# DLRM tower: ninth one-hot product table, separate PSUM banks and semaphores for products and flips, pair packing shared by the Vector and Scalar engines, a rebuilt job schedule

A Trainium2 kernel in raw Bass, reviewed for correctness before it was run.

## The reference

~~~python
import numpy as np
import jax
import jax.numpy as jnp
def _softmax(x, axis=-1):
    return jax.nn.softmax(x, axis=axis)
def _gelu(x):
    return jax.nn.gelu(x, approximate=True)
def _silu(x):
    return jax.nn.silu(x)
def _sigmoid(x):
    return jax.nn.sigmoid(x)
def _layernorm(x, axis=-1, eps=1e-05):
    m = jnp.mean(x, axis=axis, keepdims=True)
    v = jnp.var(x, axis=axis, keepdims=True)
    return (x - m) / jnp.sqrt(v + eps)
def _scatter_add(tgt, idx, src, axis=0):
    return tgt.at[idx].add(src)
def _segment_sum(src, seg, n):
    return jax.ops.segment_sum(src, seg, n)
kernel_name = 'mk_dlrm_tower_d1_rec_r8_b4df61'
def setup_inputs(seed: int=0):
    np.random.seed(seed)
    _w = jnp.asarray
    def _rec_inputs():
        import jax
        import jax.numpy as jnp
        _tk = jax.random.key(seed)
        ids = jnp.stack([jax.random.randint(jax.random.fold_in(_tk, 200 + f), (512,), 0, v, jnp.int32) for f, v in enumerate([1000, 125000, 1250, 1250, 12500, 1250, 12500, 12500, 12500, 1250, 1250, 1250, 1000, 1000, 12500, 1250, 12500, 12500, 1250, 1250, 12500, 1250, 1000, 1250, 1250, 1250])], axis=1)
        tbl_0 = 0.05 * jax.random.normal(jax.random.fold_in(_tk, 500 + 0), (1000, 128), jnp.float32)
        tbl_1 = 0.05 * jax.random.normal(jax.random.fold_in(_tk, 500 + 1), (125000, 128), jnp.float32)
        tbl_2 = 0.05 * jax.random.normal(jax.random.fold_in(_tk, 500 + 2), (1250, 128), jnp.float32)
        tbl_3 = 0.05 * jax.random.normal(jax.random.fold_in(_tk, 500 + 3), (1250, 128), jnp.float32)
        tbl_4 = 0.05 * jax.random.normal(jax.random.fold_in(_tk, 500 + 4), (12500, 128), jnp.float32)
        tbl_5 = 0.05 * jax.random.normal(jax.random.fold_in(_tk, 500 + 5), (1250, 128), jnp.float32)
        tbl_6 = 0.05 * jax.random.normal(jax.random.fold_in(_tk, 500 + 6), (12500, 128), jnp.float32)
        tbl_7 = 0.05 * jax.random.normal(jax.random.fold_in(_tk, 500 + 7), (12500, 128), jnp.float32)
        tbl_8 = 0.05 * jax.random.normal(jax.random.fold_in(_tk, 500 + 8), (12500, 128), jnp.float32)
        tbl_9 = 0.05 * jax.random.normal(jax.random.fold_in(_tk, 500 + 9), (1250, 128), jnp.float32)
        tbl_10 = 0.05 * jax.random.normal(jax.random.fold_in(_tk, 500 + 10), (1250, 128), jnp.float32)
        tbl_11 = 0.05 * jax.random.normal(jax.random.fold_in(_tk, 500 + 11), (1250, 128), jnp.float32)
        tbl_12 = 0.05 * jax.random.normal(jax.random.fold_in(_tk, 500 + 12), (1000, 128), jnp.float32)
        tbl_13 = 0.05 * jax.random.normal(jax.random.fold_in(_tk, 500 + 13), (1000, 128), jnp.float32)
        tbl_14 = 0.05 * jax.random.normal(jax.random.fold_in(_tk, 500 + 14), (12500, 128), jnp.float32)
        tbl_15 = 0.05 * jax.random.normal(jax.random.fold_in(_tk, 500 + 15), (1250, 128), jnp.float32)
        tbl_16 = 0.05 * jax.random.normal(jax.random.fold_in(_tk, 500 + 16), (12500, 128), jnp.float32)
        tbl_17 = 0.05 * jax.random.normal(jax.random.fold_in(_tk, 500 + 17), (12500, 128), jnp.float32)
        tbl_18 = 0.05 * jax.random.normal(jax.random.fold_in(_tk, 500 + 18), (1250, 128), jnp.float32)
        tbl_19 = 0.05 * jax.random.normal(jax.random.fold_in(_tk, 500 + 19), (1250, 128), jnp.float32)
        tbl_20 = 0.05 * jax.random.normal(jax.random.fold_in(_tk, 500 + 20), (12500, 128), jnp.float32)
        tbl_21 = 0.05 * jax.random.normal(jax.random.fold_in(_tk, 500 + 21), (1250, 128), jnp.float32)
        tbl_22 = 0.05 * jax.random.normal(jax.random.fold_in(_tk, 500 + 22), (1000, 128), jnp.float32)
        tbl_23 = 0.05 * jax.random.normal(jax.random.fold_in(_tk, 500 + 23), (1250, 128), jnp.float32)
        tbl_24 = 0.05 * jax.random.normal(jax.random.fold_in(_tk, 500 + 24), (1250, 128), jnp.float32)
        tbl_25 = 0.05 * jax.random.normal(jax.random.fold_in(_tk, 500 + 25), (1250, 128), jnp.float32)
        _rk = jax.random.fold_in(_tk, 7)
        r_dense_features = -0.000520686 + 1.00062 * jax.random.normal(jax.random.fold_in(_rk, 101), (512, 128), jnp.float32)
        W_top1 = 0.0405887 * jax.random.normal(jax.random.fold_in(_tk, 801), (607, 512), jnp.float32)
        W_top2 = 0.0441942 * jax.random.normal(jax.random.fold_in(_tk, 802), (512, 256), jnp.float32)
        W_top3 = 0.0625 * jax.random.normal(jax.random.fold_in(_tk, 803), (256, 1), jnp.float32)
        b_top1 = jnp.zeros((512,), jnp.float32)
        b_top2 = jnp.zeros((256,), jnp.float32)
        return (r_dense_features, ids, tbl_0, tbl_1, tbl_2, tbl_3, tbl_4, tbl_5, tbl_6, tbl_7, tbl_8, tbl_9, tbl_10, tbl_11, tbl_12, tbl_13, tbl_14, tbl_15, tbl_16, tbl_17, tbl_18, tbl_19, tbl_20, tbl_21, tbl_22, tbl_23, tbl_24, tbl_25, W_top1, b_top1, W_top2, b_top2, W_top3)
    r_dense_features, ids, tbl_0, tbl_1, tbl_2, tbl_3, tbl_4, tbl_5, tbl_6, tbl_7, tbl_8, tbl_9, tbl_10, tbl_11, tbl_12, tbl_13, tbl_14, tbl_15, tbl_16, tbl_17, tbl_18, tbl_19, tbl_20, tbl_21, tbl_22, tbl_23, tbl_24, tbl_25, W_top1, b_top1, W_top2, b_top2, W_top3 = _rec_inputs()
    def _L0_rec_setup():
        import jax, jax.numpy as jnp
        import numpy as np
        B, F, D = (2048, 26, 128)
        key = jax.random.key(seed)
        k1, k2 = jax.random.split(key)
        dense_features = jax.random.normal(k1, (B, D), dtype=jnp.float32)
        sparse_values = jax.random.normal(k2, (B, F, D), dtype=jnp.float32)
        return {'dense_features': dense_features, 'sparse_values': sparse_values}
    _L0_rec_all = _L0_rec_setup()
    _L0_rec_in = {k: v for k, v in _L0_rec_all.items() if k in ()}
    del _L0_rec_all
    return {'r_dense_features': r_dense_features, 'ids': ids, 'tbl_0': tbl_0, 'tbl_1': tbl_1, 'tbl_2': tbl_2, 'tbl_3': tbl_3, 'tbl_4': tbl_4, 'tbl_5': tbl_5, 'tbl_6': tbl_6, 'tbl_7': tbl_7, 'tbl_8': tbl_8, 'tbl_9': tbl_9, 'tbl_10': tbl_10, 'tbl_11': tbl_11, 'tbl_12': tbl_12, 'tbl_13': tbl_13, 'tbl_14': tbl_14, 'tbl_15': tbl_15, 'tbl_16': tbl_16, 'tbl_17': tbl_17, 'tbl_18': tbl_18, 'tbl_19': tbl_19, 'tbl_20': tbl_20, 'tbl_21': tbl_21, 'tbl_22': tbl_22, 'tbl_23': tbl_23, 'tbl_24': tbl_24, 'tbl_25': tbl_25, 'W_top1': W_top1, 'b_top1': b_top1, 'W_top2': W_top2, 'b_top2': b_top2, 'W_top3': W_top3}
def reference(r_dense_features, ids, tbl_0, tbl_1, tbl_2, tbl_3, tbl_4, tbl_5, tbl_6, tbl_7, tbl_8, tbl_9, tbl_10, tbl_11, tbl_12, tbl_13, tbl_14, tbl_15, tbl_16, tbl_17, tbl_18, tbl_19, tbl_20, tbl_21, tbl_22, tbl_23, tbl_24, tbl_25, W_top1, b_top1, W_top2, b_top2, W_top3):
    import jax
    import jax.numpy as jnp
    def _L0_rec_ref(dense_features, sparse_values):
        import jax, jax.numpy as jnp
        import numpy as np
        B, F, D = (2048, 26, 128)
        sd = jnp.einsum('bfd,bd->bf', sparse_values, dense_features)
        ss = jnp.einsum('bfd,bgd->bfg', sparse_values, sparse_values)
        iu, ju = jnp.triu_indices(F, k=1)
        pairs = ss[:, iu, ju]
        return jnp.concatenate([dense_features, sd, pairs], axis=1)
    e = jnp.stack([tbl_0[ids[:, 0]], tbl_1[ids[:, 1]], tbl_2[ids[:, 2]], tbl_3[ids[:, 3]], tbl_4[ids[:, 4]], tbl_5[ids[:, 5]], tbl_6[ids[:, 6]], tbl_7[ids[:, 7]], tbl_8[ids[:, 8]], tbl_9[ids[:, 9]], tbl_10[ids[:, 10]], tbl_11[ids[:, 11]], tbl_12[ids[:, 12]], tbl_13[ids[:, 13]], tbl_14[ids[:, 14]], tbl_15[ids[:, 15]], tbl_16[ids[:, 16]], tbl_17[ids[:, 17]], tbl_18[ids[:, 18]], tbl_19[ids[:, 19]], tbl_20[ids[:, 20]], tbl_21[ids[:, 21]], tbl_22[ids[:, 22]], tbl_23[ids[:, 23]], tbl_24[ids[:, 24]], tbl_25[ids[:, 25]]], axis=1)
    z = _L0_rec_ref(r_dense_features, e)
    z = z.reshape(z.shape[0], -1)
    h = jnp.concatenate([z, r_dense_features], axis=1)
    h = jnp.maximum(h @ W_top1 + b_top1, 0.0)
    h = jnp.maximum(h @ W_top2 + b_top2, 0.0)
    y = h @ W_top3
    return y
_drawn_inputs = setup_inputs
def setup_inputs(seed=0):
    import zlib
    import numpy as np
    out = dict(_drawn_inputs(seed))
    spreads = {'b_top1': (0.0, 0.1), 'b_top2': (0.0, 0.1)}
    factors = {}
    for name, (base, spread) in spreads.items():
        noise = np.random.default_rng([zlib.crc32(name.encode()), seed]).standard_normal(out[name].shape)
        drawn = base * np.exp(spread * noise) if base else spread * noise
        out[name] = jnp.asarray(drawn.astype(out[name].dtype))
    for name, factor in factors.items():
        out[name] = (out[name] * factor).astype(out[name].dtype)
    return out
~~~

## The kernel before

This version passed the check below.

~~~python
import concourse.bass as bass
from concourse import mybir
from contextlib import ExitStack
def dlrm_tower(nc, dense_t, ids, ids_t, tables, w1, b1_t, w2, b2_t, w3_t, out):
    fp32 = mybir.dt.float32
    fp32r = mybir.dt.float32r
    i32 = mybir.dt.int32
    ALU = mybir.AluOpType
    ACT = mybir.ActivationFunctionType
    P = 128
    D, B = dense_t.shape
    F = len(tables)
    N = F + 1
    BLOCK = 32
    SLOT = 28
    TILES = B // P
    H1, H2 = w2.shape
    H1B, H2B = H1 // P, H2 // P
    PAIRS = N * (N - 1) // 2
    KC = 3
    KP = PAIRS // KC
    PAIR0 = [g * (N - 1) - g * (g - 1) // 2 for g in range(N)]
    HALF = BLOCK // 2
    BY_PRODUCT = [f for f in (0, 12, 13, 22, 23, 24, 25, 11) if tables[f].shape[0] <= 10 * P and tables[f].shape[0] % P]
    GATHERED = [f for f in range(F) if f not in BY_PRODUCT]
    GROUP = 4
    GROUPS = [GATHERED[i:i + GROUP] for i in range(0, len(GATHERED), GROUP)]
    NG = len(GROUPS)
    def full(f):
        return tables[f].shape[0] // P
    def half(f):
        return (full(f) + 1) // 2
    def chunks(f):
        return [P] * full(f) + [tables[f].shape[0] % P]
    MAXC = max(len(chunks(f)) for f in BY_PRODUCT)
    SIZES = sorted({tables[f].shape[0] for f in BY_PRODUCT})
    PARTS = 3
    TBUF = 2
    IBUF = 4
    OBUF = 8
    JBUF = 2
    GBUF = 2
    JOBS = []
    flips = [("flip", t, g) for t in range(TILES) for g in range(NG)]
    for n in range(len(BY_PRODUCT)):
        JOBS.append(("product", n, None))
        if n > 0:
            JOBS += [flips.pop(0)]
            if n % 4 == 3:
                JOBS += [flips.pop(0)]
    while flips[0][1] == 0:
        JOBS.append(flips.pop(0))
    GQ = BLOCK
    grams = [[("gram", t, q) for q in range(P // GQ)] for t in range(TILES)]
    JOBS += grams[0]
    for t in range(TILES):
        flip = [flips.pop(0) for _ in range(len(flips)) if flips[0][1] == t + 1]
        JOBS += flip
        if t + 1 < TILES:
            JOBS += grams[t + 1][:-1]
        JOBS.append(("turn", t, None))
        if t + 1 < TILES:
            JOBS += grams[t + 1][-1:]
        JOBS.append(("layer1", t, None))
        JOBS += flips[:1]
        JOBS.append(("layer2", t, None))
        JOBS += flips[1:2]
        JOBS.append(("layer3", t, None))
        flips = flips[2:]
    COLUMN_JOBS = [j for j in JOBS if j[0] in ("product", "flip")]
    def column_jobs_for(t):
        return 1 + max(n for n, j in enumerate(COLUMN_JOBS) if j[0] == "product" or j[1] <= t)
    def runs(group):
        found = []
        for i, f in enumerate(group):
            if found and found[-1][1] + found[-1][2] == f:
                found[-1][2] += 1
            else:
                found.append([i, f, 1])
        return found
    with ExitStack() as ctx:
        def sb(name, shape, dt=fp32):
            return ctx.enter_context(nc.sbuf_tensor(name, shape, dt))
        def ps(name, shape):
            return ctx.enter_context(nc.psum_tensor(name, shape, fp32))
        def sem(name):
            return ctx.enter_context(nc.semaphore(name))
        index = sb("index", [P, TILES, F], i32)
        id_row = sb("id_row", [P, IBUF, B], i32)
        minus_row = {s: sb(f"minus_row_{s}", [P, 2]) for s in SIZES}
        table = sb("table", [P, TBUF, MAXC, D])
        table_hi = sb("table_hi", [P, TBUF, MAXC, D], fp32r)
        table_lo = sb("table_lo", [P, TBUF, MAXC, D], fp32r)
        offset = sb("offset", [P, IBUF, B])
        onehot = sb("onehot", [P, OBUF, B], fp32r)
        gap = sb("gap", [P, B])
        last_onehot = sb("last_onehot", [P, TBUF, B], fp32r)
        rows = sb("rows", [P, TILES, len(GATHERED), D])
        et = sb("et", [P, B, SLOT])
        dense = sb("dense", [P, B])
        ident = sb("ident", [P, P])
        w1d = sb("w1d", [P, 2, H1])
        w1s = sb("w1s", [P, H1])
        w1p = sb("w1p", [KP, KC, H1])
        w2s = sb("w2s", [P, H1B, H2])
        w3s = sb("w3s", [P, H2B])
        b1s = sb("b1s", [P, H1B])
        b2s = sb("b2s", [P, H2B])
        gram_t = sb("gram_t", [P, F, BLOCK])
        pairs = sb("pairs", [P, PAIRS])
        pairs_t = sb("pairs_t", [KP, KC, P])
        h1 = sb("h1", [P, H1B, P])
        h2 = sb("h2", [P, H2B, P])
        y = sb("y", [1, B])
        job_ps = ps("job_ps", [P, JBUF, 512])
        gram_ps = ps("gram_ps", [P, GBUF, 2, 512])
        z_ps = ps("z_ps", [P, 512])
        h_ps = ps("h_ps", [P, 512])
        index_loaded = sem("index_loaded")
        id_row_loaded = [sem(f"id_row_loaded_{n}") for n in range(len(BY_PRODUCT))]
        table_loaded = [[sem(f"table_loaded_{n}_{i}") for i in range(PARTS)] for n in range(len(BY_PRODUCT))]
        dense_loaded = sem("dense_loaded")
        w1d_loaded = sem("w1d_loaded")
        w1p_loaded = sem("w1p_loaded")
        w2_loaded = sem("w2_loaded")
        small_loaded = sem("small_loaded")
        gathered = [[sem(f"gathered_{t}_{g}") for g in range(NG)] for t in range(TILES)]
        ident_zeroed = sem("ident_zeroed")
        ident_ready = sem("ident_ready")
        minus_row_ready = sem("minus_row_ready")
        gram_ps_zeroed = sem("gram_ps_zeroed")
        hi_ready = sem("hi_ready")
        lo_ready = sem("lo_ready")
        dense_placed = sem("dense_placed")
        w1_summed = sem("w1_summed")
        offset_ready = sem("offset_ready")
        gap_ready = sem("gap_ready")
        onehot_ready = sem("onehot_ready")
        last_onehot_ready = sem("last_onehot_ready")
        onehot_used = sem("onehot_used")
        flip_done = sem("flip_done")
        job_drained = sem("job_drained")
        gram_done = sem("gram_done")
        gram_turned = sem("gram_turned")
        pairs_packed = sem("pairs_packed")
        pairs_turned = sem("pairs_turned")
        pairs_t_ready = sem("pairs_t_ready")
        h1_done = sem("h1_done")
        h1_low_ready = sem("h1_low_ready")
        h1_high_ready = sem("h1_high_ready")
        h2_done = sem("h2_done")
        h2_low_ready = sem("h2_low_ready")
        h2_high_ready = sem("h2_high_ready")
        y_done = sem("y_done")
        y_ready = sem("y_ready")
        stored = sem("stored")
        def parts(f, *held):
            c = full(f)
            whole = tables[f][0:c * P, :].rearrange("(p c) d -> p c d", c=c)
            for c0, c1 in ((0, half(f)), (half(f), c)):
                yield whole[:, c0:c1, :], *(h[:, c0:c1, :] for h in held)
            yield tables[f][c * P:, :], *(h[0:tables[f].shape[0] % P, c, :] for h in held)
        def parts_before(n):
            return PARTS * n
        def full_before(n):
            return sum(full(f) for f in BY_PRODUCT[:n])
        def uses_before_full(k):
            return k + sum(k > full_before(n + 1) for n in range(len(BY_PRODUCT)))
        def chunks_before(n):
            return sum(len(chunks(f)) for f in BY_PRODUCT[:n])
        block = ctx.enter_context(nc.Block())
        @block.sync
        def _(sp):
            sp.dma_start(index[:], ids.rearrange("(t p) f -> p t f", p=P)).then_inc(index_loaded, 16)
            for n, f in enumerate(BY_PRODUCT):
                if n >= IBUF:
                    sp.wait_ge(offset_ready, n - IBUF + 1)
                    sp.wait_ge(last_onehot_ready, n - IBUF + 1)
                sp.dma_start(id_row[:, n % IBUF, :], ids_t[f:f + 1, :].to_broadcast([P, B]))\
                  .then_inc(id_row_loaded[n], 16)
                if n >= TBUF:
                    sp.wait_ge(hi_ready, parts_before(n - TBUF + 1))
                    sp.wait_ge(lo_ready, parts_before(n - TBUF + 1))
                for i, (part, dst) in enumerate(parts(f, table[:, n % TBUF])):
                    sp.dma_start(dst, part).then_inc(table_loaded[n][i], 16)
                if n == 1:
                    sp.dma_start(dense[:], dense_t).then_inc(dense_loaded, 16)
                if n == 3:
                    sp.dma_start(w1d[:, 0, :], w1[0:P, :]).then_inc(w1d_loaded, 16)
                    sp.dma_start(w1d[:, 1, :], w1[P + PAIRS:, :]).then_inc(w1d_loaded, 16)
                    sp.dma_start(w1p[:], w1[P:P + PAIRS, :].rearrange("(c p) n -> p c n", p=KP))\
                      .then_inc(w1p_loaded, 16)
                    sp.dma_start(w2s[:], w2.rearrange("(c p) n -> p c n", p=P)).then_inc(w2_loaded, 16)
                    sp.dma_start(b1s[:], b1_t).then_inc(small_loaded, 16)
                    sp.dma_start(b2s[:], b2_t).then_inc(small_loaded, 16)
                    sp.dma_start(w3s[:], w3_t).then_inc(small_loaded, 16)
            sp.wait_ge(y_ready, TILES)
            sp.dma_start(out.rearrange("b a -> a b"), y[:]).then_inc(stored, 16)
            sp.wait_ge(stored, 16)
        @block.gpsimd
        def _(pool):
            nc.gpsimd.memset(ident[:], 0.0).then_inc(ident_zeroed, 1)
            for s in SIZES:
                nc.gpsimd.iota(minus_row[s][:, 0:1], [[0, 1]], base=0, channel_multiplier=-(s // P),
                               allow_small_or_imprecise_dtypes=True).then_inc(minus_row_ready, 1)
                nc.gpsimd.iota(minus_row[s][:, 1:2], [[0, 1]], base=-(s // P * P), channel_multiplier=-1,
                               allow_small_or_imprecise_dtypes=True).then_inc(minus_row_ready, 1)
            pool.wait_ge(ident_zeroed, 1)
            nc.gpsimd.affine_select(out=ident[:], in_=ident[:], compare_op=ALU.not_equal, fill=1.0, base=0,
                                    pattern=[[-1, P]], channel_multiplier=1).then_inc(ident_ready, 1)
            pool.wait_ge(index_loaded, 16)
            for t in range(TILES):
                for g, group in enumerate(GROUPS):
                    for i, f in enumerate(group):
                        nc.gpsimd.indirect_dma_start(
                            rows[:, t, g * GROUP + i, :], None, tables[f],
                            bass.IndirectOffsetOnAxis(index[:, t, f:f + 1], 0)).then_inc(gathered[t][g], 16)
        @block.vector
        def _(dve):
            nc.vector.memset(gram_ps[:], 0.0).then_inc(gram_ps_zeroed, 1)
            def make_low_part(n, f):
                if n >= TBUF:
                    dve.wait_ge(onehot_used, chunks_before(n - TBUF + 1))
                for i, (_, whole, hi, lo) in enumerate(parts(f, table[:, n % TBUF], table_hi[:, n % TBUF],
                                                             table_lo[:, n % TBUF])):
                    dve.wait_ge(hi_ready, parts_before(n) + i + 1)
                    nc.vector.tensor_tensor(lo, whole, hi.bitcast(fp32), ALU.subtract).then_inc(lo_ready, 1)
            def make_onehots(n, f, c0, c1):
                dve.wait_ge(offset_ready, n + 1)
                for c in range(c0, c1):
                    done = full_before(n) + c
                    if done >= OBUF:
                        dve.wait_ge(onehot_used, uses_before_full(done - OBUF + 1))
                    nc.vector.tensor_scalar(onehot[:, done % OBUF, :], offset[:, n % IBUF, :],
                                            float(c), None, ALU.is_equal).then_inc(onehot_ready, 1)
            def pack_pairs(t):
                dve.wait_ge(gram_done, P // GQ * (t + 1))
                if t:
                    dve.wait_ge(pairs_packed, F * t)
                nc.vector.transpose(
                    gram_t[:].rearrange("p g (k i) -> p g k i", k=2),
                    gram_ps[:, t % GBUF, :, 0:HALF * F].rearrange("p k (i g) -> p g k i", g=F))\
                    .then_inc(gram_turned, 1)
                dve.wait_ge(gram_turned, t + 1)
                if t:
                    dve.wait_ge(pairs_turned, t)
                for g in range(F):
                    nc.vector.tensor_copy(pairs[:, PAIR0[g]:PAIR0[g] + F - g],
                                          gram_t[:, g, g:F]).then_inc(pairs_packed, 1)
            for kind, a, b in JOBS:
                if kind == "product":
                    f = BY_PRODUCT[a]
                    if a == 0:
                        make_onehots(a, f, 0, half(f))
                        make_low_part(a, f)
                        make_onehots(a, f, half(f), full(f))
                    else:
                        make_onehots(a, f, 0, full(f))
                    if a + 1 < len(BY_PRODUCT):
                        make_low_part(a + 1, BY_PRODUCT[a + 1])
                    if a == 4:
                        dve.wait_ge(w1d_loaded, 32)
                        nc.vector.tensor_tensor(w1s[:], w1d[:, 0, :], w1d[:, 1, :], ALU.add).then_inc(w1_summed, 1)
                elif kind == "gram" and b == P // GQ - 1:
                    pack_pairs(a)
                elif kind == "layer1":
                    dve.wait_ge(h1_done, 2 * a + 2)
                    if a:
                        dve.wait_ge(h2_done, 2 * a)
                    else:
                        dve.wait_ge(small_loaded, 48)
                    for m in range(H1B // 2, H1B):
                        o = (m - H1B // 2) * P
                        nc.vector.tensor_scalar(h1[:, m, :], z_ps[:, o:o + P], b1s[:, m:m + 1], 0.0,
                                                ALU.add, ALU.max).then_inc(h1_high_ready, 1)
                elif kind == "layer2":
                    dve.wait_ge(h2_done, 2 * a + 2)
                    if a:
                        dve.wait_ge(y_done, a)
                    nc.vector.tensor_scalar(h2[:, 1, :], z_ps[:, 0:P], b2s[:, 1:2], 0.0,
                                            ALU.add, ALU.max).then_inc(h2_high_ready, 1)
        @block.scalar
        def _(act):
            def make_high_part(n, f):
                if n >= TBUF:
                    act.wait_ge(onehot_used, chunks_before(n - TBUF + 1))
                for i, (_, whole, hi) in enumerate(parts(f, table[:, n % TBUF], table_hi[:, n % TBUF])):
                    act.wait_ge(table_loaded[n][i], 16)
                    nc.scalar.activation(hi, whole, ACT.Copy).then_inc(hi_ready, 1)
            def make_offset(n, f):
                act.wait_ge(id_row_loaded[n], 16)
                if n >= IBUF:
                    act.wait_ge(onehot_ready, full_before(n - IBUF + 1))
                nc.scalar.activation(offset[:, n % IBUF, :], id_row[:, n % IBUF, :], ACT.Identity,
                                     bias=minus_row[tables[f].shape[0]][:, 0:1]).then_inc(offset_ready, 1)
            def make_last_onehot(n, f):
                k = tables[f].shape[0] % P
                if n:
                    act.wait_ge(last_onehot_ready, n)
                nc.scalar.activation(gap[0:k, :], id_row[0:k, n % IBUF, :], ACT.Abs,
                                     bias=minus_row[tables[f].shape[0]][0:k, 1:2]).then_inc(gap_ready, 1)
                act.wait_ge(gap_ready, n + 1)
                if n >= TBUF:
                    act.wait_ge(onehot_used, chunks_before(n - TBUF + 1))
                nc.scalar.activation(last_onehot[0:k, n % TBUF, :], gap[0:k, :], ACT.Relu, scale=-1.0,
                                     bias=1.0).then_inc(last_onehot_ready, 1)
            drained = 0
            act.wait_ge(minus_row_ready, 2 * len(SIZES))
            make_offset(0, BY_PRODUCT[0])
            make_high_part(0, BY_PRODUCT[0])
            make_last_onehot(0, BY_PRODUCT[0])
            make_offset(1, BY_PRODUCT[1])
            act.wait_ge(dense_loaded, 16)
            nc.scalar.activation(et[:, :, 0], dense[:], ACT.Copy).then_inc(dense_placed, 1)
            for kind, a, b in JOBS:
                if kind == "product" and a + 1 < len(BY_PRODUCT):
                    make_high_part(a + 1, BY_PRODUCT[a + 1])
                    make_last_onehot(a + 1, BY_PRODUCT[a + 1])
                    if a + 2 < len(BY_PRODUCT):
                        make_offset(a + 2, BY_PRODUCT[a + 2])
                if kind == "product":
                    act.wait_ge(onehot_used, chunks_before(a + 1))
                    nc.scalar.activation(et[:, :, BY_PRODUCT[a] + 1], job_ps[:, drained % JBUF, :],
                                         ACT.Copy).then_inc(job_drained, 1)
                    drained += 1
                elif kind == "flip":
                    act.wait_ge(flip_done, NG * a + b + 1)
                    found = runs(GROUPS[b])
                    for i, f, k in found:
                        copy = nc.scalar.activation(
                            et[:, a * P:(a + 1) * P, f + 1:f + 1 + k].rearrange("p b f -> p f b"),
                            job_ps[:, drained % JBUF, i * P:(i + k) * P].rearrange("p (f b) -> p f b", b=P),
                            ACT.Copy)
                    copy.then_inc(job_drained, 1)
                    drained += 1
                elif kind == "turn":
                    act.wait_ge(pairs_turned, a + 1)
                    if a:
                        act.wait_ge(h1_done, 2 * a)
                    nc.scalar.activation(pairs_t[:].rearrange("p c b -> p (c b)"), z_ps[0:KP, 0:KC * P],
                                         ACT.Copy).then_inc(pairs_t_ready, 1)
                elif kind == "layer1":
                    if a == 0:
                        act.wait_ge(small_loaded, 48)
                    else:
                        act.wait_ge(h2_done, 2 * a)
                    act.wait_ge(h1_done, 2 * a + 1)
                    for m in range(H1B // 2):
                        nc.scalar.activation(h1[:, m, :], h_ps[:, m * P:(m + 1) * P],
                                             ACT.Relu, bias=b1s[:, m:m + 1]).then_inc(h1_low_ready, 1)
                elif kind == "layer2":
                    act.wait_ge(h2_done, 2 * a + 1)
                    if a:
                        act.wait_ge(y_done, a)
                    nc.scalar.activation(h2[:, 0, :], h_ps[:, 0:P], ACT.Relu,
                                         bias=b2s[:, 0:1]).then_inc(h2_low_ready, 1)
                elif kind == "layer3":
                    act.wait_ge(y_done, a + 1)
                    nc.scalar.activation(y[:, a * P:(a + 1) * P], h_ps[0:1, 0:P], ACT.Copy)\
                      .then_inc(y_ready, 1)
        @block.tensor
        def _(pe):
            pe.wait_ge(ident_ready, 1)
            jobs = 0
            for kind, a, b in JOBS:
                if kind in ("product", "flip"):
                    bank = jobs % JBUF
                    if jobs >= JBUF:
                        pe.wait_ge(job_drained, jobs - JBUF + 1)
                    jobs += 1
                if kind == "product":
                    f = BY_PRODUCT[a]
                    for c, k in enumerate(chunks(f)):
                        if c in (0, half(f), full(f)):
                            part = parts_before(a) + (0, half(f), full(f)).index(c) + 1
                            pe.wait_ge(hi_ready, part)
                            pe.wait_ge(lo_ready, part)
                        if c < full(f):
                            pe.wait_ge(onehot_ready, full_before(a) + c + 1)
                            hot = onehot[:, (full_before(a) + c) % OBUF, :]
                        else:
                            pe.wait_ge(last_onehot_ready, a + 1)
                            hot = last_onehot[0:k, a % TBUF, :]
                        nc.tensor.matmul(job_ps[:, bank, :], table_hi[0:k, a % TBUF, c, :], hot,
                                         start=c == 0, stop=False)
                        nc.tensor.matmul(job_ps[:, bank, :], table_lo[0:k, a % TBUF, c, :], hot,
                                         start=False, stop=c == full(f)).then_inc(onehot_used, 1)
                elif kind == "flip":
                    pe.wait_ge(gathered[a][b], 16 * len(GROUPS[b]))
                    for i in range(len(GROUPS[b])):
                        flip = nc.tensor.transpose(job_ps[:, bank, i * P:(i + 1) * P],
                                                   rows[:, a, b * GROUP + i, :], ident[:])
                    flip.then_inc(flip_done, 1)
                elif kind == "gram":
                    if b == 0:
                        pe.wait_ge(job_drained, column_jobs_for(a))
                        if a == 0:
                            pe.wait_ge(dense_placed, 1)
                            pe.wait_ge(gram_ps_zeroed, 1)
                        if a >= GBUF:
                            pe.wait_ge(gram_turned, a - GBUF + 1)
                    for i in range(GQ):
                        e = et[:, a * P + b * GQ + i, :]
                        o = (i % HALF) * F
                        gram = nc.tensor.matmul(gram_ps[b * GQ:b * GQ + F, a % GBUF, i // HALF, o:o + F],
                                                e[:, 1:N], e[:, 0:F], start=True, stop=True)
                    gram.then_inc(gram_done, 1)
                elif kind == "turn":
                    if a:
                        pe.wait_ge(h2_high_ready, a)
                    for c in range(KC):
                        pe.wait_ge(pairs_packed, F * a + sum(PAIR0[g] < (c + 1) * KP for g in range(F)))
                        turn = nc.tensor.transpose(z_ps[0:KP, c * P:(c + 1) * P],
                                                   pairs[:, c * KP:(c + 1) * KP], ident[:])
                    turn.then_inc(pairs_turned, 1)
                elif kind == "layer1":
                    if a == 0:
                        pe.wait_ge(w1_summed, 1)
                        pe.wait_ge(dense_loaded, 16)
                        pe.wait_ge(w1p_loaded, 16)
                    else:
                        pe.wait_ge(y_ready, a)
                    for m in range(H1B):
                        if m == H1B // 2:
                            pe.wait_ge(pairs_t_ready, a + 1)
                        o = (h_ps if m < H1B // 2 else z_ps)[:, (m % 2) * P:(m % 2 + 1) * P]
                        nc.tensor.matmul(o, w1s[:, m * P:(m + 1) * P], dense[:, a * P:(a + 1) * P],
                                         start=True, stop=False)
                        if m == 0:
                            pe.wait_ge(pairs_t_ready, a + 1)
                        for c in range(KC):
                            layer = nc.tensor.matmul(o, w1p[:, c, m * P:(m + 1) * P], pairs_t[:, c, :],
                                                     start=False, stop=c == KC - 1)
                        if m % 2:
                            layer.then_inc(h1_done, 1)
                elif kind == "layer2":
                    if a == 0:
                        pe.wait_ge(w2_loaded, 16)
                    for m in range(H2B):
                        for c in range(H1B):
                            if m == 0 and c == 0:
                                pe.wait_ge(h1_low_ready, H1B // 2 * (a + 1))
                            elif m == 0 and c >= H1B // 2:
                                pe.wait_ge(h1_high_ready, H1B // 2 * (a - 1) + c + 1)
                            layer = nc.tensor.matmul((h_ps, z_ps)[m][:, 0:P], w2s[:, c, m * P:(m + 1) * P],
                                                     h1[:, c, :], start=c == 0, stop=c == H1B - 1)
                        layer.then_inc(h2_done, 1)
                else:
                    pe.wait_ge(h2_low_ready, a + 1)
                    pe.wait_ge(h2_high_ready, a + 1)
                    if a == 0:
                        pe.wait_ge(small_loaded, 48)
                    for c in range(H2B):
                        layer = nc.tensor.matmul(h_ps[0:1, 0:P], w3s[:, c:c + 1], h2[:, c, :],
                                                 start=c == 0, stop=c == H2B - 1)
                    layer.then_inc(y_done, 1)
def kernel(**inputs):
    import numpy as np
    import concourse.bacc as bacc
    from concourse.bass_utils import run_bass_kernel_spmd
    def columns(v):
        return v.reshape(-1, 128).T
    given = {
        "dense_t": np.asarray(inputs["r_dense_features"]).T,
        "ids": np.asarray(inputs["ids"]),
        "ids_t": np.asarray(inputs["ids"]).T,
        **{f"tbl_{f}": np.asarray(inputs[f"tbl_{f}"]) for f in range(26)},
        "w1": np.asarray(inputs["W_top1"]),
        "b1_t": columns(np.asarray(inputs["b_top1"])),
        "w2": np.asarray(inputs["W_top2"]),
        "b2_t": columns(np.asarray(inputs["b_top2"])),
        "w3_t": columns(np.asarray(inputs["W_top3"])),
    }
    nc = bacc.Bacc("TRN2", target_bir_lowering=False, num_devices=1)
    arrays, aps = {}, {}
    for name, array in given.items():
        arrays[name] = np.ascontiguousarray(array)
        aps[name] = nc.dram_tensor(name, arrays[name].shape, mybir.dt.from_np(arrays[name].dtype),
                                   kind="ExternalInput").ap()
    out = nc.dram_tensor("out", (512, 1), mybir.dt.float32, kind="ExternalOutput").ap()
    dlrm_tower(nc, aps["dense_t"], aps["ids"], aps["ids_t"], [aps[f"tbl_{f}"] for f in range(26)],
               aps["w1"], aps["b1_t"], aps["w2"], aps["b2_t"], aps["w3_t"], out)
    return run_bass_kernel_spmd(nc, [arrays], core_ids=[0]).results[0]["out"]
~~~

## The change

The change moves one more small table (10) from the indirect gathers to the one-hot products, and uses the otherwise idle `h_ps` and `z_ps` as the two product banks so that flips keep `flip_ps` to themselves. The Gram transpose is split into a low part of 12 feature rows and a high part of 14. ScalarE packs the low pairs while VectorE packs the high ones, each with its own semaphore. The row biases are now produced by positive iotas and one negating ScalarE copy, the first table part becomes a fixed two-chunk `HEAD`, and the job list is rebuilt so that flips fill the gaps between products and layers.

~~~diff
--- before.py
+++ after.py
@@ -19,58 +19,45 @@
     PAIRS = N * (N - 1) // 2
     KC = 3
     KP = PAIRS // KC
     PAIR0 = [g * (N - 1) - g * (g - 1) // 2 for g in range(N)]
+    SHARE = 12
     HALF = BLOCK // 2
-    BY_PRODUCT = [f for f in (0, 12, 13, 22, 23, 24, 25, 11) if tables[f].shape[0] <= 10 * P and tables[f].shape[0] % P]
+    BY_PRODUCT = [f for f in (0, 12, 13, 22, 23, 24, 25, 11, 10) if tables[f].shape[0] <= 10 * P and tables[f].shape[0] % P]
     GATHERED = [f for f in range(F) if f not in BY_PRODUCT]
     GROUP = 4
     GROUPS = [GATHERED[i:i + GROUP] for i in range(0, len(GATHERED), GROUP)]
     NG = len(GROUPS)
     def full(f):
         return tables[f].shape[0] // P
-    def half(f):
-        return (full(f) + 1) // 2
     def chunks(f):
         return [P] * full(f) + [tables[f].shape[0] % P]
     MAXC = max(len(chunks(f)) for f in BY_PRODUCT)
     SIZES = sorted({tables[f].shape[0] for f in BY_PRODUCT})
+    HEAD = 2
     PARTS = 3
     TBUF = 2
     IBUF = 4
     OBUF = 8
     JBUF = 2
     GBUF = 2
+    GQ = BLOCK
+    QUARTERS = P // GQ
+    flips = [("flip", t, g) for t in range(TILES) for g in range(NG)]
+    def next_flips(n):
+        return [flips.pop(0) for _ in range(min(n, len(flips)))]
     JOBS = []
-    flips = [("flip", t, g) for t in range(TILES) for g in range(NG)]
-    for n in range(len(BY_PRODUCT)):
-        JOBS.append(("product", n, None))
-        if n > 0:
-            JOBS += [flips.pop(0)]
-            if n % 4 == 3:
-                JOBS += [flips.pop(0)]
-    while flips[0][1] == 0:
-        JOBS.append(flips.pop(0))
-    GQ = BLOCK
-    grams = [[("gram", t, q) for q in range(P // GQ)] for t in range(TILES)]
-    JOBS += grams[0]
+    for n, f in enumerate(BY_PRODUCT):
+        JOBS += [("product", n, None), *next_flips(2 if n in (4, 7) else 1)]
+    JOBS += [("gram", 0, q) for q in range(QUARTERS)]
     for t in range(TILES):
-        flip = [flips.pop(0) for _ in range(len(flips)) if flips[0][1] == t + 1]
-        JOBS += flip
         if t + 1 < TILES:
-            JOBS += grams[t + 1][:-1]
+            JOBS += next_flips(NG * (t + 2) - TILES * NG + len(flips))
+            JOBS += [("gram", t + 1, q) for q in range(QUARTERS - 1)]
         JOBS.append(("turn", t, None))
         if t + 1 < TILES:
-            JOBS += grams[t + 1][-1:]
-        JOBS.append(("layer1", t, None))
-        JOBS += flips[:1]
-        JOBS.append(("layer2", t, None))
-        JOBS += flips[1:2]
-        JOBS.append(("layer3", t, None))
-        flips = flips[2:]
-    COLUMN_JOBS = [j for j in JOBS if j[0] in ("product", "flip")]
-    def column_jobs_for(t):
-        return 1 + max(n for n, j in enumerate(COLUMN_JOBS) if j[0] == "product" or j[1] <= t)
+            JOBS.append(("gram", t + 1, QUARTERS - 1))
+        JOBS += [("layer1", t, None), *next_flips(2), ("layer2", t, None), *next_flips(1), ("layer3", t, None)]
     def runs(group):
         found = []
         for i, f in enumerate(group):
             if found and found[-1][1] + found[-1][2] == f:
@@ -86,9 +73,10 @@
         def sem(name):
             return ctx.enter_context(nc.semaphore(name))
         index = sb("index", [P, TILES, F], i32)
         id_row = sb("id_row", [P, IBUF, B], i32)
-        minus_row = {s: sb(f"minus_row_{s}", [P, 2]) for s in SIZES}
+        row = sb("row", [P, len(SIZES), 2])
+        minus_row = sb("minus_row", [P, len(SIZES), 2])
         table = sb("table", [P, TBUF, MAXC, D])
         table_hi = sb("table_hi", [P, TBUF, MAXC, D], fp32r)
         table_lo = sb("table_lo", [P, TBUF, MAXC, D], fp32r)
         offset = sb("offset", [P, IBUF, B])
@@ -111,9 +99,9 @@
         pairs_t = sb("pairs_t", [KP, KC, P])
         h1 = sb("h1", [P, H1B, P])
         h2 = sb("h2", [P, H2B, P])
         y = sb("y", [1, B])
-        job_ps = ps("job_ps", [P, JBUF, 512])
+        flip_ps = ps("flip_ps", [P, JBUF, 512])
         gram_ps = ps("gram_ps", [P, GBUF, 2, 512])
         z_ps = ps("z_ps", [P, 512])
         h_ps = ps("h_ps", [P, 512])
         index_loaded = sem("index_loaded")
@@ -126,8 +114,9 @@
         small_loaded = sem("small_loaded")
         gathered = [[sem(f"gathered_{t}_{g}") for g in range(NG)] for t in range(TILES)]
         ident_zeroed = sem("ident_zeroed")
         ident_ready = sem("ident_ready")
+        row_ready = sem("row_ready")
         minus_row_ready = sem("minus_row_ready")
         gram_ps_zeroed = sem("gram_ps_zeroed")
         hi_ready = sem("hi_ready")
         lo_ready = sem("lo_ready")
@@ -138,12 +127,14 @@
         onehot_ready = sem("onehot_ready")
         last_onehot_ready = sem("last_onehot_ready")
         onehot_used = sem("onehot_used")
         flip_done = sem("flip_done")
-        job_drained = sem("job_drained")
+        product_drained = sem("product_drained")
+        flip_drained = sem("flip_drained")
         gram_done = sem("gram_done")
         gram_turned = sem("gram_turned")
-        pairs_packed = sem("pairs_packed")
+        pairs_low_packed = sem("pairs_low_packed")
+        pairs_high_packed = sem("pairs_high_packed")
         pairs_turned = sem("pairs_turned")
         pairs_t_ready = sem("pairs_t_ready")
         h1_done = sem("h1_done")
         h1_low_ready = sem("h1_low_ready")
@@ -156,11 +147,13 @@
         stored = sem("stored")
         def parts(f, *held):
             c = full(f)
             whole = tables[f][0:c * P, :].rearrange("(p c) d -> p c d", c=c)
-            for c0, c1 in ((0, half(f)), (half(f), c)):
+            for c0, c1 in ((0, HEAD), (HEAD, c)):
                 yield whole[:, c0:c1, :], *(h[:, c0:c1, :] for h in held)
             yield tables[f][c * P:, :], *(h[0:tables[f].shape[0] % P, c, :] for h in held)
+        def size_of(f):
+            return SIZES.index(tables[f].shape[0])
         def parts_before(n):
             return PARTS * n
         def full_before(n):
             return sum(full(f) for f in BY_PRODUCT[:n])
@@ -199,13 +192,13 @@
             sp.wait_ge(stored, 16)
         @block.gpsimd
         def _(pool):
             nc.gpsimd.memset(ident[:], 0.0).then_inc(ident_zeroed, 1)
-            for s in SIZES:
-                nc.gpsimd.iota(minus_row[s][:, 0:1], [[0, 1]], base=0, channel_multiplier=-(s // P),
-                               allow_small_or_imprecise_dtypes=True).then_inc(minus_row_ready, 1)
-                nc.gpsimd.iota(minus_row[s][:, 1:2], [[0, 1]], base=-(s // P * P), channel_multiplier=-1,
-                               allow_small_or_imprecise_dtypes=True).then_inc(minus_row_ready, 1)
+            for i, s in enumerate(SIZES):
+                nc.gpsimd.iota(row[:, i, 0:1], [[0, 1]], base=0, channel_multiplier=s // P,
+                               allow_small_or_imprecise_dtypes=True).then_inc(row_ready, 1)
+                nc.gpsimd.iota(row[:, i, 1:2], [[0, 1]], base=s // P * P, channel_multiplier=1,
+                               allow_small_or_imprecise_dtypes=True).then_inc(row_ready, 1)
             pool.wait_ge(ident_zeroed, 1)
             nc.gpsimd.affine_select(out=ident[:], in_=ident[:], compare_op=ALU.not_equal, fill=1.0, base=0,
                                     pattern=[[-1, P]], channel_multiplier=1).then_inc(ident_ready, 1)
             pool.wait_ge(index_loaded, 16)
@@ -232,38 +225,38 @@
                     if done >= OBUF:
                         dve.wait_ge(onehot_used, uses_before_full(done - OBUF + 1))
                     nc.vector.tensor_scalar(onehot[:, done % OBUF, :], offset[:, n % IBUF, :],
                                             float(c), None, ALU.is_equal).then_inc(onehot_ready, 1)
-            def pack_pairs(t):
-                dve.wait_ge(gram_done, P // GQ * (t + 1))
-                if t:
-                    dve.wait_ge(pairs_packed, F * t)
-                nc.vector.transpose(
-                    gram_t[:].rearrange("p g (k i) -> p g k i", k=2),
-                    gram_ps[:, t % GBUF, :, 0:HALF * F].rearrange("p k (i g) -> p g k i", g=F))\
-                    .then_inc(gram_turned, 1)
-                dve.wait_ge(gram_turned, t + 1)
-                if t:
-                    dve.wait_ge(pairs_turned, t)
-                for g in range(F):
-                    nc.vector.tensor_copy(pairs[:, PAIR0[g]:PAIR0[g] + F - g],
-                                          gram_t[:, g, g:F]).then_inc(pairs_packed, 1)
+            def turn_grams(t):
+                dve.wait_ge(gram_done, QUARTERS * (t + 1))
+                grams = gram_ps[:, t % GBUF, :, 0:HALF * F].rearrange("p k (i g) -> p g k i", g=F)
+                for g0, g1, read, count in ((0, SHARE, pairs_low_packed, SHARE), (SHARE, F, pairs_high_packed, F - SHARE)):
+                    if t:
+                        dve.wait_ge(read, count * t)
+                    nc.vector.transpose(gram_t[:, g0:g1, :].rearrange("p g (k i) -> p g k i", k=2),
+                                        grams[:, g0:g1]).then_inc(gram_turned, 1)
             for kind, a, b in JOBS:
                 if kind == "product":
                     f = BY_PRODUCT[a]
                     if a == 0:
-                        make_onehots(a, f, 0, half(f))
+                        make_onehots(a, f, 0, HEAD)
                         make_low_part(a, f)
-                        make_onehots(a, f, half(f), full(f))
+                        make_onehots(a, f, HEAD, full(f))
                     else:
                         make_onehots(a, f, 0, full(f))
                     if a + 1 < len(BY_PRODUCT):
                         make_low_part(a + 1, BY_PRODUCT[a + 1])
                     if a == 4:
                         dve.wait_ge(w1d_loaded, 32)
                         nc.vector.tensor_tensor(w1s[:], w1d[:, 0, :], w1d[:, 1, :], ALU.add).then_inc(w1_summed, 1)
-                elif kind == "gram" and b == P // GQ - 1:
-                    pack_pairs(a)
+                elif kind == "gram" and b == QUARTERS - 1:
+                    turn_grams(a)
+                    dve.wait_ge(gram_turned, 2 * (a + 1))
+                    if a:
+                        dve.wait_ge(pairs_turned, a)
+                    for g in range(SHARE, F):
+                        nc.vector.tensor_copy(pairs[:, PAIR0[g]:PAIR0[g + 1]],
+                                              gram_t[:, g, g:F]).then_inc(pairs_high_packed, 1)
                 elif kind == "layer1":
                     dve.wait_ge(h1_done, 2 * a + 2)
                     if a:
                         dve.wait_ge(h2_done, 2 * a)
@@ -291,22 +284,23 @@
                 act.wait_ge(id_row_loaded[n], 16)
                 if n >= IBUF:
                     act.wait_ge(onehot_ready, full_before(n - IBUF + 1))
                 nc.scalar.activation(offset[:, n % IBUF, :], id_row[:, n % IBUF, :], ACT.Identity,
-                                     bias=minus_row[tables[f].shape[0]][:, 0:1]).then_inc(offset_ready, 1)
+                                     bias=minus_row[:, size_of(f), 0:1]).then_inc(offset_ready, 1)
             def make_last_onehot(n, f):
                 k = tables[f].shape[0] % P
                 if n:
                     act.wait_ge(last_onehot_ready, n)
                 nc.scalar.activation(gap[0:k, :], id_row[0:k, n % IBUF, :], ACT.Abs,
-                                     bias=minus_row[tables[f].shape[0]][0:k, 1:2]).then_inc(gap_ready, 1)
+                                     bias=minus_row[0:k, size_of(f), 1:2]).then_inc(gap_ready, 1)
                 act.wait_ge(gap_ready, n + 1)
                 if n >= TBUF:
                     act.wait_ge(onehot_used, chunks_before(n - TBUF + 1))
                 nc.scalar.activation(last_onehot[0:k, n % TBUF, :], gap[0:k, :], ACT.Relu, scale=-1.0,
                                      bias=1.0).then_inc(last_onehot_ready, 1)
-            drained = 0
-            act.wait_ge(minus_row_ready, 2 * len(SIZES))
+            act.wait_ge(row_ready, 2 * len(SIZES))
+            nc.scalar.activation(minus_row[:], row[:], ACT.Copy, scale=-1.0).then_inc(minus_row_ready, 1)
+            act.wait_ge(minus_row_ready, 1)
             make_offset(0, BY_PRODUCT[0])
             make_high_part(0, BY_PRODUCT[0])
             make_last_onehot(0, BY_PRODUCT[0])
             make_offset(1, BY_PRODUCT[1])
@@ -319,21 +313,26 @@
                     if a + 2 < len(BY_PRODUCT):
                         make_offset(a + 2, BY_PRODUCT[a + 2])
                 if kind == "product":
                     act.wait_ge(onehot_used, chunks_before(a + 1))
-                    nc.scalar.activation(et[:, :, BY_PRODUCT[a] + 1], job_ps[:, drained % JBUF, :],
-                                         ACT.Copy).then_inc(job_drained, 1)
-                    drained += 1
+                    nc.scalar.activation(et[:, :, BY_PRODUCT[a] + 1], (h_ps, z_ps)[a % 2][:],
+                                         ACT.Copy).then_inc(product_drained, 1)
                 elif kind == "flip":
                     act.wait_ge(flip_done, NG * a + b + 1)
                     found = runs(GROUPS[b])
                     for i, f, k in found:
                         copy = nc.scalar.activation(
                             et[:, a * P:(a + 1) * P, f + 1:f + 1 + k].rearrange("p b f -> p f b"),
-                            job_ps[:, drained % JBUF, i * P:(i + k) * P].rearrange("p (f b) -> p f b", b=P),
+                            flip_ps[:, (NG * a + b) % JBUF, i * P:(i + k) * P].rearrange("p (f b) -> p f b", b=P),
                             ACT.Copy)
-                    copy.then_inc(job_drained, 1)
-                    drained += 1
+                    copy.then_inc(flip_drained, 1)
+                elif kind == "gram" and b == QUARTERS - 1:
+                    act.wait_ge(gram_turned, 2 * a + 1)
+                    if a:
+                        act.wait_ge(pairs_turned, a)
+                    for g in range(SHARE):
+                        nc.scalar.activation(pairs[:, PAIR0[g]:PAIR0[g + 1]], gram_t[:, g, g:F],
+                                             ACT.Copy).then_inc(pairs_low_packed, 1)
                 elif kind == "turn":
                     act.wait_ge(pairs_turned, a + 1)
                     if a:
                         act.wait_ge(h1_done, 2 * a)
@@ -360,46 +359,47 @@
                       .then_inc(y_ready, 1)
         @block.tensor
         def _(pe):
             pe.wait_ge(ident_ready, 1)
-            jobs = 0
             for kind, a, b in JOBS:
-                if kind in ("product", "flip"):
-                    bank = jobs % JBUF
-                    if jobs >= JBUF:
-                        pe.wait_ge(job_drained, jobs - JBUF + 1)
-                    jobs += 1
                 if kind == "product":
+                    if a >= 2:
+                        pe.wait_ge(product_drained, a - 1)
+                    product_ps = (h_ps, z_ps)[a % 2]
                     f = BY_PRODUCT[a]
                     for c, k in enumerate(chunks(f)):
-                        if c in (0, half(f), full(f)):
-                            part = parts_before(a) + (0, half(f), full(f)).index(c) + 1
+                        if c in (0, HEAD, full(f)):
+                            part = parts_before(a) + (0, HEAD, full(f)).index(c) + 1
                             pe.wait_ge(hi_ready, part)
                             pe.wait_ge(lo_ready, part)
                         if c < full(f):
                             pe.wait_ge(onehot_ready, full_before(a) + c + 1)
                             hot = onehot[:, (full_before(a) + c) % OBUF, :]
                         else:
                             pe.wait_ge(last_onehot_ready, a + 1)
                             hot = last_onehot[0:k, a % TBUF, :]
-                        nc.tensor.matmul(job_ps[:, bank, :], table_hi[0:k, a % TBUF, c, :], hot,
+                        nc.tensor.matmul(product_ps[:], table_hi[0:k, a % TBUF, c, :], hot,
                                          start=c == 0, stop=False)
-                        nc.tensor.matmul(job_ps[:, bank, :], table_lo[0:k, a % TBUF, c, :], hot,
+                        nc.tensor.matmul(product_ps[:], table_lo[0:k, a % TBUF, c, :], hot,
                                          start=False, stop=c == full(f)).then_inc(onehot_used, 1)
                 elif kind == "flip":
+                    n = NG * a + b
+                    if n >= JBUF:
+                        pe.wait_ge(flip_drained, n - JBUF + 1)
                     pe.wait_ge(gathered[a][b], 16 * len(GROUPS[b]))
                     for i in range(len(GROUPS[b])):
-                        flip = nc.tensor.transpose(job_ps[:, bank, i * P:(i + 1) * P],
+                        flip = nc.tensor.transpose(flip_ps[:, n % JBUF, i * P:(i + 1) * P],
                                                    rows[:, a, b * GROUP + i, :], ident[:])
                     flip.then_inc(flip_done, 1)
                 elif kind == "gram":
                     if b == 0:
-                        pe.wait_ge(job_drained, column_jobs_for(a))
+                        pe.wait_ge(flip_drained, NG * (a + 1))
                         if a == 0:
+                            pe.wait_ge(product_drained, len(BY_PRODUCT))
                             pe.wait_ge(dense_placed, 1)
                             pe.wait_ge(gram_ps_zeroed, 1)
                         if a >= GBUF:
-                            pe.wait_ge(gram_turned, a - GBUF + 1)
+                            pe.wait_ge(gram_turned, 2 * (a - GBUF + 1))
                     for i in range(GQ):
                         e = et[:, a * P + b * GQ + i, :]
                         o = (i % HALF) * F
                         gram = nc.tensor.matmul(gram_ps[b * GQ:b * GQ + F, a % GBUF, i // HALF, o:o + F],
@@ -408,9 +408,14 @@
                 elif kind == "turn":
                     if a:
                         pe.wait_ge(h2_high_ready, a)
                     for c in range(KC):
-                        pe.wait_ge(pairs_packed, F * a + sum(PAIR0[g] < (c + 1) * KP for g in range(F)))
+                        packed = sum(PAIR0[g] < (c + 1) * KP for g in range(F))
+                        if packed <= SHARE:
+                            pe.wait_ge(pairs_low_packed, SHARE * a + packed)
+                        else:
+                            pe.wait_ge(pairs_low_packed, SHARE * (a + 1))
+                            pe.wait_ge(pairs_high_packed, (F - SHARE) * a + packed - SHARE)
                         turn = nc.tensor.transpose(z_ps[0:KP, c * P:(c + 1) * P],
                                                    pairs[:, c * KP:(c + 1) * KP], ident[:])
                     turn.then_inc(pairs_turned, 1)
                 elif kind == "layer1":
~~~

## The check

The check is the build for the chip, then a run in the instruction-level simulator with its race detector on. The run must end, and the outputs must be finite and agree with the reference within bounds. The ways it can end:

A. it passes
B. a data race: two accesses to the same memory (SBUF, PSUM or DRAM) that nothing orders, a PSUM bank conflict among them
C. a semaphore race: a wait that different increments can meet, or an increment or clear that is not ordered with a wait and can change what the wait sees
D. deadlock or hang: instructions wait on each other for ever, whether the build finds the cycle, the simulator stops, or the run times out
E. NaN or inf turns up in an output or on the way
F. wrong values: finite, but they differ from the reference by more than the check allows
G. a read of memory that was never written or still holds another tile's data, or an access out of bounds
H. the build refuses the kernel: no space, an operand or instruction that the hardware rules do not allow, or a check of the builder such as low-precision accumulation
I. the chip stops the program with an error

## The review, before the run

**Schedule.** There are 9 products and 17 gathered tables, so `NG` = 5 and there are 20 flips. The product phase takes 9 + 2 = 11 flips, (0,0) to (2,0).
- At t=0 the count is 10 − 20 + 9 = −1, and `range(-1)` is empty. Three flips follow around layers 1 and 2.
- At t=1 the count is 15 − 20 + 6 = 1, which is flip (2,4). At t=2 it is 2, which are (3,3) and (3,4).
- Every flip of tile t therefore precedes gram t, and none is left over.

**Product banks.** PE writes `(h_ps, z_ps)[a % 2]` and ACT drains it. `pe.wait_ge(product_drained, a - 1)` means product a−2 has been read. Gram 0 waits for all nine drains before any turn or layer writes those banks, so the reuse of `z_ps` and `h_ps` is ordered. The first matmul has `start=c == 0`, so old bits do no harm.

**Flip banks.** PE and ACT both use slot (5a+b) % 2. Flip n waits for n−1 drains, so flip n−2 is out. `flip_drained >= NG * (a + 1)` covers every gathered column of tile a. Later tiles write other ranges of `et`.

**Gram and pair handoff, the least trusted place.** `gram_turned` now rises twice per tile, low then high, from DVE alone.
- ACT waits for 2a+1, DVE for 2(a+1), and PE for 2(a−1) before reusing a `gram_ps` buffer. All three match.
- `gram_t` low is overwritten only after `pairs_low_packed` reaches 12t, and high after `pairs_high_packed` reaches 14t.
- ACT writes pair columns 0–245 and DVE 246–350, since `PAIR0[12]` = 246. Both wait for `pairs_turned >= a` before overwriting.
- For the turn, `packed` is 5, 12 and 26. Columns 0–116 need g ≤ 4 and columns 117–233 need g ≤ 11, so the low semaphore suffices. The last slice waits for 12(a+1) and 14a+14.
- `PAIR0` has 27 entries, so `PAIR0[g + 1]` is valid at g=25 and gives 351.
- The split transposes cover 12·32 and 14·32 columns, whole 32×32 blocks, with the same operand form as before.

**Deadlock.** In `JOBS`, gram (t+1,3) follows turn t. ACT releases `pairs_t` at the turn before it waits for the next `gram_turned`. DVE's next low transpose needs the previous tile's ACT copies, which come earlier in ACT order. PE's layer 1 needs the turn, not the later packing. No cycle is found.

**Table ring.** At n=8, SP needs five offsets and five last one-hots, then 21 `hi_ready` and 21 `lo_ready`. These are products 0–6, produced by ACT and DVE during jobs up to product 5. Besides `table_loaded`, `make_high_part(a + 1)` waits only for products that PE has finished. `HEAD` = 2 is below 7 and 9, so each product still has three distinct parts and the waits agree.

**Biases.** Four iotas meet `row_ready >= 4`. The negating copy is followed by `act.wait_ge(minus_row_ready, 1)` before any bias read. `size_of(f)` picks 1000 or 1250. The values are small integers, so negation is exact.

**Space and initialisation.** PSUM is 2+4+1+1 = 8 banks. SBUF is about 188 KiB per partition, under the roughly 208 KiB that the Trainium skill's SBUF page calls usable. The semaphores number about 100. The one-table group reads only the 128 columns it wrote. The unused Gram rows are still zeroed by the memset.

**Numerics.** Table 10 uses the existing hi/lo split with exact one-hots. The ACT pair copies are plain fp32.

The remaining doubts are small. One is the partial slice `grams[:, g0:g1]` of a rearranged view. The other is `ACT.Copy` with a scale, although the skill's ScalarE page describes scale as a general activation operand.

Chances: A 90%, B 3%, C 1%, D 2%, E 0.5%, F 1.5%, G 0.5%, H 1.5%, I 0%.

Forecast: A

## The result

The version passed the check.

## Why

The pass fits the waits in the code. These are the riskiest places.

**Product banks.** PE writes product a to `(h_ps, z_ps)[a % 2]`, and ACT drains the same choice.
- `pe.wait_ge(product_drained, a - 1)` means product a−2 has left the bank.
- Turns and layers later reuse both banks. Gram 0 comes before them in PE order and holds `pe.wait_ge(product_drained, len(BY_PRODUCT))`.
- Without that wait, the Gram matmuls could read product columns of `et` before ACT wrote them, which is a race.

**Flip banks.** `flip_ps` has its own count, (5a+b) % 2 on both engines, and flips stay in that order in `JOBS`. `pe.wait_ge(flip_drained, n - JBUF + 1)` covers flip n−2. One shared drain count with the old formula would also have been safe, since the job two of its own kind back is at least two jobs back in the list, but it would have tied each kind's banks to the other kind's drains.

**Schedule.**
- The product phase takes 11 of the 20 flips. The counts at t = 0, 1 and 2 are −1, 1 and 2, and three flips follow in the layers of t = 0 and of t = 1.
- Every flip of tile t thus precedes gram t, so `pe.wait_ge(flip_drained, NG * (a + 1))` can be met.
- A flip of tile t placed after gram t in the list would leave PE waiting for a drain whose transpose lies later in its own stream.

**Product phase order.** In ACT's stream the preparation of product a+1 precedes the drain of product a, and the next flip's drain comes after both. PE's product a+1 therefore needs nothing that lies behind ACT's wait on that flip. The flip itself waits on gathers that depend on no product.

**Pair packing.**
- DVE alone raises `gram_turned`, low then high, so ACT's `2 * a + 1` proves the low half and DVE's `2 * (a + 1)` proves both.
- PE's `2 * (a - GBUF + 1)` frees a Gram buffer only after both transposes. The old unscaled `a - GBUF + 1` would not by itself have covered both transposes of tile a−2. Here PE would still have been held back, because its turn of tile a−2 stands earlier in its stream and waits for that tile's DVE copies, which follow both transposes.
- ACT writes `pairs` columns 0–245 and DVE 246–350, since `PAIR0[12]` is 246. Both wait for `pairs_turned`.
- The three turn slices need 5, 12 and 26 rows. The first two use only `pairs_low_packed`, and the last waits on both counts.
- One count raised by both engines, with the old turn waits, would have let DVE's increments satisfy a wait of the first two slices, which is meant for ACT's rows.

**Overwriting `gram_t`.** Each half waits for its own reader, 12t low and 14t high.

**Bias.** `row_ready` reaches 4, the copy applies `scale=-1.0`, and `act.wait_ge(minus_row_ready, 1)` precedes every read. The values are small integers, so negation is exact.

**Table parts.** `HEAD` is 2 and `full(f)` is 7 or 9, so each product still has three parts, which `PARTS = 3` assumes on ACT, DVE, PE and SP.

The single run decides only that build, race detector and values pass together. No run with one of these waits removed is shown, so each named slip is reasoning from the code (not run). Neither speed nor error margin is printed.

## On a chip

A chip run is not shown. The Trainium skill's PSUM page says that two engines on one bank and quadrant at once raise an error and can corrupt data. The semaphores in the code are meant to exclude this for the reused `h_ps` and `z_ps`, but real engine timing and the chip's own fp32r product accuracy remain unmeasured.

## The review in hindsight

The forecast of A was right. The deciding step was counting the new semaphores in numbers instead of trusting their names: `gram_turned` as 2a+1, 2(a+1) and 2(a−1), and the turn slices as 5, 12 and 26 rows against `SHARE` = 12. Working out the flip counts of −1, 1 and 2 closed the other main risk, that a Gram job might precede its flips.

One gap is real. The deadlock paragraph traced only the turn phase. In the product phase ACT's stream meets product and flip waits in turn, in a new job order, and the review did not say why a flip wait on ACT cannot hold up PE's next product. The order in the ACT block answers it: `make_high_part(a + 1, ...)` and `make_last_onehot(a + 1, ...)` stand before the drain of product a, hence before the following flip.

The two doubts left at the end, the partial slice of the rearranged Gram view and `ACT.Copy` with a scale, were fairly kept small. Both went through the build and the run.

## What to carry to other kernels

When one signal per trip becomes two, rescale every wait on it, including the wait that frees the source buffer. When two engines share a job, give each its own count and show with numbers that their write ranges do not overlap. When a job list that several engines walk is rebuilt, list the jobs in order and check that each wait's producer does not stand, in its own engine's stream, behind anything that needs that wait to be met.
